# A change to a kernel

A Trainium2 kernel in raw Bass. Each change is traced through the code before it is run; then its result is given, and at the end why.

## The kernel

This version passes the check below. Parts that the changes do not touch are left out, as marked.

~~~python
from contextlib import ExitStack
import concourse.bass as bass
from concourse import mybir
ALU = mybir.AluOpType
ACT = mybir.ActivationFunctionType
AX = mybir.AxisListType
F32 = mybir.dt.float32
F32R = mybir.dt.float32r
U32 = mybir.dt.uint32
P = 128
BLK = 512
TPB = BLK // P
EPS = 1e-5
def build_kernel(nc, d, out):
    S, D = d["L0_attn_h_t"].shape[1:]
    NT = S // P
    NB = S // BLK
    C = d["L0_attn_W_DQ"].shape[1]
    H = d["L0_attn_W_QR"].shape[1] // C
# ... lines 20 to 22 left out
    SCALE = float(DK + C) ** -0.5
    assert D == P and DK == P and NT == 16 and H == 8 and C == 32
    ctx = ExitStack()
    with ctx:
        def sb(name, shape, dt=F32):
            return ctx.enter_context(nc.sbuf_tensor(name, shape, dt))
        def sem(name):
            return ctx.enter_context(nc.semaphore(name))
        ps = ctx.enter_context(nc.psum_tensor("ps", [P, 8, BLK], F32))
        X = sb("X", [P, NT, D])
        ident = sb("ident", [P, P])
        ones_row = sb("ones_row", [1, P])
        mhalf = sb("mhalf", [P, TPB])
        E = d["L0_ffn_gate_w"].shape[0]
        BN = d["L0_ffn_down_w"].shape[1]
        A = d["L1_attn_W_anchor"].shape[0]
        H1 = d["L1_attn_W_out"].shape[1] // A
        HP = H1 // 2
        M1 = d["L1_ffn_w_g"].shape[2]
        CH = E * M1 // P
# ... lines 43 to 47 left out
        up0_b = sb("up0_b", [E, D])
        emb = sb("emb", [P, 2 * HP, D])
        anchor = sb("anchor", [A, A])
# ... lines 51 to 59 stand in the diff
        mv = sb("mv", [P, 2, TPB, 2])
        rstd = sb("rstd", [P, 2, TPB])
        vare = sb("vare", [P, 2, TPB])
        ua = sb("ua", [P, NT, H * C])
        ld_l0, ld_l1a, ld_l1f = sem("ld_l0"), sem("ld_l1a"), sem("ld_l1f")
        attn = ctx.enter_context(ExitStack())
        def sb(name, shape, dt=F32, stack=attn):
            return stack.enter_context(nc.sbuf_tensor(name, shape, dt))
# ... lines 68 to 78 left out
        def sb(name, shape, dt=F32, stack=folding):
            return stack.enter_context(nc.sbuf_tensor(name, shape, dt))
# ... lines 81 to 98 left out
        hn = sb("hn", [P, 2, TPB, D])
        hT = sb("hT", [P, 2, BLK])
# ... lines 101 to 120 left out
        with nc.Block() as block:
            @block.sync
            def _(sp):
                x_v = d["L0_attn_h_t"].rearrange("a (t p) d -> p (a t) d", p=P)
                for b in range(NB):
                    sp.dma_start(X[:, b * TPB:(b + 1) * TPB, :], x_v[:, b * TPB:(b + 1) * TPB, :]).then_inc(ld_x[b], 16)
                for r in (0, BN):
                    sp.dma_start(down0[r:r + BN, :, :], d["L0_ffn_down_w"].rearrange("e c d -> c e d")).then_inc(ld_l0, 16)
                    with nc.allow_non_contiguous_dma("8 x 64 words"):
                        sp.dma_start(down0_b[r:r + BN, :], d["L0_ffn_down_b"].rearrange("e c -> c e")).then_inc(ld_l0, 16)
                sp.dma_start(gate0[:, :], d["L0_ffn_gate_w"]).then_inc(ld_l0, 16)
                sp.dma_start(up0[:, :, :], d["L0_ffn_up_w"].rearrange("e d c -> d e c")).then_inc(ld_l0, 16)
                sp.dma_start(up0_b[:, :], d["L0_ffn_up_b"]).then_inc(ld_l0, 16)
                sp.dma_start(emb[:, :, :], d["L1_attn_W_emb"].rearrange("(t p) d -> p t d", p=P)).then_inc(ld_l1a, 16)
# ... lines 135 to 144 stand in the diff
            @block.scalar
            def _(act):
                def load(dst, src):
# ... lines 148 to 201 left out
            def _(pool):
# ... lines 203 to 236 left out
            def _(dve):
# ... lines 238 to 264 left out
                for b in range(NB):
# ... lines 266 to 276 left out
                    cols = slice(b * BLK, (b + 1) * BLK)
# ... lines 278 to 284 left out
            def _(pe):
# ... lines 286 to 337 left out
        def sb(name, shape, dt=F32):
            return attn.enter_context(nc.sbuf_tensor(name, shape, dt))
# ... lines 340 to 368 left out
        with nc.Block() as block:
            @block.gpsimd
            def _(pool):
                def weights(h):
                    for part, w in enumerate((wa_hi, wa_lo)):
                        pool.tensor_copy(w_head[:, part, :], w[:, bass.ds(h, 1), :].rearrange("p a c -> p (a c)")).then_inc(s_wh, 1)
                def low(g, b4):
                    pool.wait_ge(s_phi, g + 1)
                    pool.tensor_tensor(p_lo[:, b4, :], p32[:, b4 % 2, :], p_hi[:, b4, :].bitcast(F32),
                                       ALU.subtract).then_inc(s_plo_pool, 1)
                def head(h):
                    for k in range(NB):
                        for p in ON_POOL:
                            low(PAIRS * (4 * h + k) + p, p % 4)
                        if k == 1:
                            pool.wait_ge(s_qps, 4 * h + 4)
                            weights(h + 1)
                weights(0)
                head(0)
                with pool.Fori(1, H) as h:
                    head(h)
            @block.tensor
            def _(pe):
                def query(n, k, head):
                    bank = 7 - k % 2
                    pe.wait_ge(s_wh, 2 * (head + 1))
                    cols = cq[:, k * BLK:(k + 1) * BLK]
# ... lines 396 to 408 left out
                def shift(n, k):
                    bank = 6 + k % 2
# ... lines 411 to 441 left out
                def head(h, h0):
                    for k in range(NB):
                        n = 4 * h + k
                        for slot in range(PAIRS):
# ... lines 446 to 455 left out
                            for j in range(2):
                                cols = slice((2 * slot + j) * P, (2 * slot + j + 1) * P)
# ... lines 458 to 488 left out
            def _(act):
# ... lines 490 to 503 left out
                def head(h, h0):
                    for k in range(NB):
                        n = 4 * h + k
                        for slot in range(PAIRS):
# ... lines 508 to 526 left out
                            act.activation(p32[:, slot % 2, :], sc_ps[slot % 2].rearrange("p a n -> p (a n)"), ACT.Exp,
                                           scale=SCALE).then_inc(s_exp, 1)
# ... lines 529 to 542 left out
            def _(dve):
# ... lines 544 to 590 left out
                normalise(NBLK - 2, 2, H - 1)
                normalise(NBLK - 1, 3, H - 1)
        attn.close()
# ... lines 594 to 610 stand in the diff
                for i in range(TPB):
                    dve.bn_stats(stats[:, b % 2, i, :], X[:, TPB * b + i, :]).then_inc(s["st"], 1)
                for i in range(TPB):
                    dve.wait_ge(s["st"], TPB * b + i + 1)
                    dve.bn_aggr(mv[:, b % 2, i, :], stats[:, b % 2, i, :]).then_inc(s["mv"], 1)
            def on_gpsimd(pool, b):
# ... lines 617 to 619 left out
                pool.tensor_scalar(vare[:, b % 2, :], mv[:, b % 2, :, 1], EPS, None, ALU.add).then_inc(s["ve"], 1)
                pool.wait_ge(s["ve"], b + 1)
                pool.tensor_tensor(rstd[:, b % 2, :], vare[:, b % 2, :], mhalf[:, :], ALU.pow).then_inc(s["rstd"], 1)
            def on_vector(dve, b):
                dve.wait_ge(s["rstd"], b + 1)
                for i in range(TPB):
                    t = TPB * b + i
                    dve.tensor_scalar(hn[:, t, :], X[:, t, :], mv[:, b % 2, i, 0:1], rstd[:, b % 2, i:i + 1],
                                      ALU.subtract, ALU.mult).then_inc(s["hn"], 1)
            def on_tensor(pe, b, bank):
                pe.wait_ge(s["hn"], TPB * (b + 1))
                for i in range(TPB):
                    last = pe.transpose(ps[:, bank, i * P:(i + 1) * P], hn[:, TPB * b + i, :], ident[:, :])
# ... lines 633 to 644 stand in the diff
                pool.memset(anchors2[:, :], 0.0).then_inc(s_c2, 1)
                pool.wait_ge(s_c2, 1)
                pool.memset(mean_col[:, :], 1.0 / S).then_inc(s_c2, 1)
                pool.wait_ge(s_c2, 2)
                pool.iota(iota8[:, :], [[1, E]], base=0, channel_multiplier=0,
                          allow_small_or_imprecise_dtypes=True).then_inc(s_c2, 1)
# ... lines 651 to 656 stand in the diff
                    if b >= 1:
                        pe.wait_ge(s_uaT, 2 * b)
                    for m in range(2):
                        for i in range(TPB):
                            last = pe.transpose(ps[:, m, i * P:(i + 1) * P], ua[:, TPB * b + i, m * P:(m + 1) * P], ident[:, :])
# ... lines 662 to 684 left out
                for half in range(2):
                    for q in range(4):
                        hp = 4 * half + q
                        last = pe.matmul(ps[:, 4 + half, q * P:(q + 1) * P], emb[:, hp, :], anchors2[:, :], start=True, stop=True)
                    last.then_inc(s_wa_ps, 1)
                pe.wait_ge(ln0["hT"], 1)
                ln0_pe(pe, 1, 3)
# ... lines 692 to 698 stand in the diff
                        last = pe.matmul(ps[:, bank, q * P:(q + 1) * P], emb[rows, HP + h // 2, :], w_oT[rows, h // 2, :],
                                         start=True, stop=True)
                    last.then_inc(s_wv_ps, 1)
# ... lines 702 to 705 left out
            def _(act):
                def out_block(b):
                    for m in range(2):
                        act.wait_ge(s_uaT_ps, 2 * b + m + 1)
                        if b >= 1:
                            act.wait_ge(s_o_ps, b)
                        act.copy(uaT[:, m, :], ps[:, m, :]).then_inc(s_uaT, 1)
                out_block(0)
                out_block(1)
                act.wait_ge(s_an_ps, 1)
                act.wait_ge(s_c2, 1)
                act.copy(anchors2[0:A, 0:A], ps[0:A, 4, 0:A]).then_inc(s_an, 1)
                act.copy(anchors2[A:P, A:P], ps[0:A, 4, 0:A]).then_inc(s_an, 1)
                act.copy(gate0T[:, :], ps[:, 4, P:P + E]).then_inc(s_an, 1)
                act.wait_ge(s_an_ps, 2)
                for m in range(2):
                    act.copy(w_oT[:, 4 * m:4 * (m + 1), :], ps[:, 5 + m, :].rearrange("p (h n) -> p h n", h=4)).then_inc(s_an, 1)
                out_block(2)
                ln0_act(act, 0, 3)
# ... lines 725 to 731 stand in the diff
                    act.copy(w_v[:, bass.ds(8 * (r // 2) + r % 2, 4, step=2), :], ps[:, (6, 7, 4, 5)[r], :].rearrange("p (h n) -> p h n", h=4)).then_inc(s_wv, 1)
                ln0_act(act, 2, 3)
                ln0_act(act, 3, 3)
            @block.vector
            def _(dve):
                for b in range(NB):
                    dve.wait_ge(s_o_ps, b + 1)
                    xb = X[:, TPB * b:TPB * (b + 1), :]
# ... lines 740 to 748 stand in the diff
        g1 = sb("g1", [1, 8])
        coef = sb("coef", [P, 4, E])
# ... lines 751 to 759 left out
        sel_uT = sb("sel_uT", [P, D])
        hid0 = sb("hid0", [P, 2, BLK])
# ... lines 762 to 768 stand in the diff
            def _(pe):
                for t in range(NT):
                    last = pe.matmul(ps[:, 0, 0:1], hn[:, t, :], mean_col[:, :], start=(t == 0), stop=(t == NT - 1))
# ... lines 772 to 777 left out
                pe.wait_ge(s_sel, 2)
                pe.transpose(ps[:, 4, 0:P], sel_d[:, :], ident[:, :]).then_inc(s_selT_ps, 1)
# ... lines 780 to 785 stand in the diff
                            pe.wait_ge(s_h0, b - 1)
                        pe.matmul(ps[:, b % 2, :], sel_dT[:, :], hT[:, b * BLK:(b + 1) * BLK], start=True, stop=True).then_inc(s_h0_ps, 1)
                    if b >= 1:
                        pe.wait_ge(s_h0, b)
                        if b >= 2:
                            pe.wait_ge(s_x2, b - 1)
                        for i in range(TPB):
                            o = ps[:, 6, i * P:(i + 1) * P]
# ... lines 794 to 803 stand in the diff
                act.copy(pooled[:, :], ps[:, 0, 0:1]).then_inc(s_pooled, 1)
                act.wait_ge(s_gv, 1)
                act.activation(g8[:, EXPD, :], ps[0:1, 1, 0:E], ACT.Exp, bias=g1[:, 0:1], accum_out=g1[:, 1:2]).then_inc(s_ge, 1)
                act.wait_ge(s_cf_ps, 1)
                act.copy(coef[:, :, :], ps[:, 2, 0:4 * E].rearrange("p (a e) -> p a e", a=4)).then_inc(s_cfd, 1)
                act.copy(pick[0:BN, :], ps[0:BN, 2, 0:E]).then_inc(s_cfd, 1)
                act.copy(pick[BN:P, :], ps[BN:P, 2, E:2 * E]).then_inc(s_cfd, 1)
                act.wait_ge(s_cf_ps, 2)
                act.copy(gb[:, :], ps[0:E, 3, 0:P]).then_inc(s_cfd, 1)
                act.wait_ge(s_selT_ps, 1)
                act.copy(sel_dT[:, :], ps[:, 4, 0:P]).then_inc(s_selT, 1)
                act.wait_ge(s_selT_ps, 2)
                act.copy(sel_uT[:, :], ps[:, 5, 0:P]).then_inc(s_selT, 1)
                act.wait_ge(s_sel, 6)
                for b in range(NB):
                    act.wait_ge(s_h0_ps, b + 1)
                    if b >= 2:
# ... lines 821 to 829 stand in the diff
            def _(dve):
                done = [0]
# ... lines 832 to 862 left out
                dve.tensor_reduce(sel_b[:, :], tmp_b[:, :], AX.X, ALU.add).then_inc(s_sel, 1)
                for b in range(NB):
                    dve.wait_ge(s_y0_ps, b + 1)
# ... lines 866 to 924 stand in the diff
                    rows = slice((h % 2) * A, (h % 2 + 1) * A)
                    hp = h // 2
                    last = pe.matmul(ps[rows, hp // 4, (hp % 4) * P:(hp % 4 + 1) * P], yT[:, h * A:(h + 1) * A], w_v[:, h, :],
# ... lines 928 to 930 left out
                for b in range(NB):
                    if b >= 2:
                        pe.wait_ge(s_x3, b - 1)
                    for i in range(TPB):
                        o = ps[:, 2 + b % 2, i * P:(i + 1) * P]
                        for hp in range(HP):
                            pe.matmul(o, pT[:, hp, b * BLK + i * P:b * BLK + (i + 1) * P], zz[:, hp, :], start=(hp == 0), stop=False)
# ... lines 938 to 947 stand in the diff
                for t in range(NT + 2):
                    if t < NT:
# ... lines 950 to 976 stand in the diff
            @block.vector
            def _(dve):
                for t in range(NT + 1):
                    if t < NT:
                        sc = ps[:, 2 * (t % 2):2 * (t % 2) + 2, :].rearrange("p m (h a) -> p (m h) a", a=A)
                        dve.wait_ge(s_ls, t + 1)
                        dve.tensor_reduce(tmax[:, t % 2, :], sc, AX.X, ALU.max).then_inc(s_tm, 1)
# ... lines 984 to 1001 stand in the diff
                dve.tensor_scalar(asum[:, 2, :], asum[:, 1, :], FMAX, None, ALU.is_le).then_inc(s_as, 1)
                dve.wait_ge(s_as, 3)
                dve.scalar_tensor_tensor(out=asum[:, 3, :], in0=asum[:, 1, :], scalar=FMAX, in1=asum[:, 2, :],
                                         op0=ALU.min, op1=ALU.mult).then_inc(s_as, 1)
                dve.wait_ge(s_as, 4)
                dve.wait_ge(s_z_ps, 1)
                for m in range(2):
                    dve.tensor_tensor(zz[:, 4 * m:4 * (m + 1), :], ps[:, m, :].rearrange("p (h n) -> p h n", h=4),
                                      asum[:, 3, 4 * m:4 * (m + 1)].unsqueeze(2).to_broadcast([P, 4, D]), ALU.mult).then_inc(s_z, 1)
                for b in range(NB):
                    dve.wait_ge(s_o1_ps, b + 1)
                    xb = X[:, TPB * b:TPB * (b + 1), :]
# ... lines 1014 to 1019 stand in the diff
        sc1 = sb("sc1", [P, NT, E])
        top1 = sb("top1", [P, NT, E])
        idx1 = sb("idx1", [P, NT, E], U32)
        idf1 = sb("idf1", [P, NT, E])
        pd = sb("pd", [P, 4, NT])
        eq = sb("eq", [P, 4, NT, E])
        gw = sb("gw", [P, NT, E])
        gT = sb("gT", [40, S], F32R)
        gTf = sb("gTf", [E, S])
        spread_f = sb("spread_f", [40, E, M1])
        spread = sb("spread", [40, E, M1], F32R)
# ... lines 1031 to 1040 stand in the diff
                pool.memset(spread_f[:, :, :], 1.0).then_inc(s_sp, 1)
                pool.wait_ge(s_sp, 1)
                for n, r in enumerate((0, 32)):
                    v = spread_f[r:r + (32 if r == 0 else E), :, :]
                    pool.affine_select(out=v, in_=v, compare_op=ALU.is_equal, fill=0.0, base=0,
                                       pattern=[[-1, E], [0, M1]], channel_multiplier=1).then_inc(s_sp, 1)
                    pool.wait_ge(s_sp, 2 + n)
# ... lines 1048 to 1105 stand in the diff
                def step(ins):
                    ins.then_inc(s_d1, 1)
                    done[0] += 1
                    dve.wait_ge(s_d1, done[0])
# ... lines 1110 to 1123 left out
                for k, p in ((0, 3), (1, 2)):
                    step(dve.tensor_tensor(eq[:, k, :, :], io, idf1[:, :, k:k + 1].to_broadcast([P, NT, E]), ALU.is_equal))
                    step(dve.tensor_tensor(eq[:, 2 + k, :, :], eq[:, k, :, :], pd[:, p, :].unsqueeze(2).to_broadcast([P, NT, E]), ALU.mult))
                step(dve.tensor_tensor(gw[:, :, :], eq[:, 2, :, :], eq[:, 3, :, :], ALU.add))
                for b in range(NB):
                    cols = slice(b * BLK, (b + 1) * BLK)
# ... lines 1130 to 1136 stand in the diff
                        dve.wait_ge(s_hid, n - 1)
                    dve.tensor_tensor(prod[:, n % 2, :], ps[:, 2 + n % 2, :], act_g[:, n % 2, :], ALU.mult).then_inc(s_pr1, 1)
# ... lines 1139 to 1151 stand in the diff
                for b in range(NB):
                    sp.wait_ge(s_x4, b + 1)
                    sp.dma_start(out_v[:, TPB * b:TPB * (b + 1), :], X[:, TPB * b:TPB * (b + 1), :]).then_inc(s_out, 16)
                sp.wait_ge(s_out, 16 * NB)
# ... lines 1156 to 1173 left out
    for i, (shape, dtype) in enumerate(_OUTS):
# ... lines 1175 to 1180 left out
~~~

## The check

Each version is built for the chip and then run in the instruction-level simulator with its race detector on. The run must end, and the outputs must be finite and agree with the reference within bounds. A version can fail by a data race, a semaphore race, a deadlock, NaN or inf, wrong values, a read of memory that it has not written, or a refusal by the build. The simulator fills memory that was never written with NaN and refuses most reads of bytes that still belong to an earlier tile.

## Change 1, to the kernel above

~~~diff
--- before.py
+++ after.py
@@ -51,9 +51,6 @@
         w_out = sb("w_out", [P, H1 * A])
         b_out = sb("b_out", [1, D])
         gate1 = sb("gate1", [P, E])
-        w_g = sb("w_g", [P, E, M1])
-        w_u = sb("w_u", [P, E, M1])
-        w_d = sb("w_d", [P, CH, D])
         g_w = sb("g_w", [P, 2, D])
         g_b = sb("g_b", [1, D])
         stats = sb("stats", [P, 2, TPB, 6])
@@ -135,10 +132,6 @@
                 sp.dma_start(anchor[:, :], d["L1_attn_W_anchor"]).then_inc(ld_l1a, 16)
                 sp.dma_start(w_out[:, :], d["L1_attn_W_out"]).then_inc(ld_l1a, 16)
                 sp.dma_start(b_out[:, :], d["L1_attn_b_out"].rearrange("(a n) -> a n", a=1)).then_inc(ld_l1a, 16)
-                sp.dma_start(gate1[:, :], d["L1_ffn_w_gate"]).then_inc(ld_l1f, 16)
-                sp.dma_start(w_g[:, :, :], d["L1_ffn_w_g"].rearrange("e d m -> d e m")).then_inc(ld_l1f, 16)
-                sp.dma_start(w_u[:, :, :], d["L1_ffn_w_u"].rearrange("e d m -> d e m")).then_inc(ld_l1f, 16)
-                sp.dma_start(w_d[:, :, :], d["L1_ffn_w_d"].rearrange("e m d -> (e m) d").rearrange("(c p) d -> p c d", p=P)).then_inc(ld_l1f, 16)
                 sp.wait_ge(s_sqe, NB)
                 sp.dma_start(sq_dram.ap().rearrange("(h s) -> h s", h=H + 1), sq[:, :].bitcast(F32)).then_inc(s_sqd, 16)
                 sp.wait_ge(s_sqd, 16)
@@ -594,17 +587,28 @@
         def sb(name, shape, dt=F32):
             return ctx.enter_context(nc.sbuf_tensor(name, shape, dt))
         hn = sb("hn_rows", [P, NT, D])
-        hT = sb("hT_cols", [P, S])
+        hT_hi = sb("hT_hi", [P, S], F32R)
+        hT_lo = sb("hT_lo", [P, S], F32R)
         uaT = sb("uaT", [P, 2, BLK])
         anchors2 = sb("anchors2", [P, P])
-        w_a = sb("w_a", [P, H1 * A])
+        w_a_hi = sb("w_a_hi", [P, H1 * A], F32R)
+        w_a_lo = sb("w_a_lo", [P, H1 * A], F32R)
+        w_hi = [sb(f"w_hi{n}", [P, E * M1], F32R) for n in range(3)]
+        w_lo = [sb(f"w_lo{n}", [P, E * M1], F32R) for n in range(3)]
+        gate1_hi = sb("gate1_hi", [P, E], F32R)
+        gate1_lo = sb("gate1_lo", [P, E], F32R)
         w_oT = sb("w_oT", [P, HP, D])
         w_v = sb("w_v", [P, H1, D])
         gate0T = sb("gate0T", [P, E])
         mean_col = sb("mean_col", [P, 1])
         iota8 = sb("iota8", [P, E])
-        def layernorm(tag, wait_x):
-            names = ("st", "mv", "ve", "rstd", "hn", "ps", "hT")
+        early = ctx.enter_context(ExitStack())
+        def sb(name, shape, dt=F32):
+            return early.enter_context(nc.sbuf_tensor(name, shape, dt))
+        hT = sb("hT_whole", [P, S])
+        w_raw = [sb(f"w_raw{n}", [P, E * M1]) for n in range(3)]
+        def layernorm(tag, wait_x, whole):
+            names = ("st", "mv", "ve", "rstd", "hn", "ps", "hT", "lo")
             s = {n: sem(f"s_{tag}_{n}") for n in names}
             def on_vector_stats(dve, b):
                 wait_x(dve, b)
@@ -633,12 +637,17 @@
                 last.then_inc(s["ps"], 1)
             def on_scalar(act, b, bank):
                 act.wait_ge(s["ps"], b + 1)
-                act.copy(hT[:, b * BLK:(b + 1) * BLK], ps[:, bank, :]).then_inc(s["hT"], 1)
-            return s, on_vector_stats, on_gpsimd, on_vector, on_tensor, on_scalar
+                act.copy((hT if whole else hT_hi)[:, b * BLK:(b + 1) * BLK], ps[:, bank, :]).then_inc(s["hT"], 1)
+            def on_vector_lo(dve, b, bank):
+                cols = slice(b * BLK, (b + 1) * BLK)
+                dve.wait_ge(s["hT"], b + 1)
+                dve.tensor_tensor(hT_lo[:, cols], ps[:, bank, :], hT_hi[:, cols].bitcast(F32), ALU.subtract).then_inc(s["lo"], 1)
+            return s, on_vector_stats, on_gpsimd, on_vector, on_tensor, on_scalar, on_vector_lo
         s_uaT_ps, s_uaT, s_o_ps, s_x1 = sem("s_uaT_ps"), sem("s_uaT"), sem("s_o_ps"), sem("s_x1")
         s_c2, s_an_ps, s_an, s_wa_ps, s_wa2 = sem("s_c2"), sem("s_an_ps"), sem("s_an"), sem("s_wa_ps"), sem("s_wa2")
         s_wv_ps, s_wv, s_g0_ps, s_g0 = sem("s_wv_ps"), sem("s_wv"), sem("s_g0_ps"), sem("s_g0")
-        ln0, ln0_stats, ln0_pool, ln0_norm, ln0_pe, ln0_act = layernorm("ln0", lambda dve, b: dve.wait_ge(s_x1, b + 1))
+        ln0, ln0_stats, ln0_pool, ln0_norm, ln0_pe, ln0_act, _ = layernorm("ln0", lambda dve, b: dve.wait_ge(s_x1, b + 1), True)
+        s_wsp, s_wa_lo = sem("s_wsp"), sem("s_wa_lo")
         with nc.Block() as block:
             @block.gpsimd
             def _(pool):
@@ -651,6 +660,14 @@
                 pool.wait_ge(s_c2, 3)
                 for b in range(NB):
                     ln0_pool(pool, b)
+            @block.sync
+            def _(sp):
+                for n, name in enumerate(("w_g", "w_u")):
+                    sp.dma_start(w_raw[n][:, :].rearrange("p (e m) -> p e m", e=E),
+                                 d[f"L1_ffn_{name}"].rearrange("e d m -> d e m")).then_inc(ld_l1f, 16)
+                sp.dma_start(w_raw[2][:, :].rearrange("p (c n) -> p c n", c=CH),
+                             d["L1_ffn_w_d"].rearrange("e m d -> (e m) d").rearrange("(c p) d -> p c d", p=P)).then_inc(ld_l1f, 16)
+                sp.dma_start(gate1[:, :], d["L1_ffn_w_gate"]).then_inc(ld_l1f, 16)
             @block.tensor
             def _(pe):
                 def out_block(b):
@@ -692,7 +709,7 @@
                 for r in range(4):
                     bank = (6, 7, 4, 5)[r]
                     if r >= 2:
-                        pe.wait_ge(s_wa2, r - 1)
+                        pe.wait_ge(s_wa_lo, r - 1)
                     for q in range(4):
                         h = 8 * (r // 2) + 2 * q + r % 2
                         rows = slice((h % 2) * A, (h % 2 + 1) * A)
@@ -725,7 +742,7 @@
                 out_block(3)
                 for m in range(2):
                     act.wait_ge(s_wa_ps, m + 1)
-                    act.copy(w_a[:, m * BLK:(m + 1) * BLK], ps[:, 4 + m, :]).then_inc(s_wa2, 1)
+                    act.copy(w_a_hi[:, m * BLK:(m + 1) * BLK], ps[:, 4 + m, :]).then_inc(s_wa2, 1)
                 ln0_act(act, 1, 3)
                 for r in range(4):
                     act.wait_ge(s_wv_ps, r + 1)
@@ -740,9 +757,10 @@
                     dve.tensor_tensor(xb, ps[:, 2, :].rearrange("p (i n) -> p i n", i=TPB), xb, ALU.add).then_inc(s_x1, 1)
                     ln0_stats(dve, b)
                     ln0_norm(dve, b)
-        picks = ctx.enter_context(ExitStack())
-        def sb(name, shape, dt=F32):
-            return picks.enter_context(nc.sbuf_tensor(name, shape, dt))
+                for m in range(2):
+                    cols = slice(m * BLK, (m + 1) * BLK)
+                    dve.wait_ge(s_wa2, m + 1)
+                    dve.tensor_tensor(w_a_lo[:, cols], ps[:, 4 + m, :], w_a_hi[:, cols].bitcast(F32), ALU.subtract).then_inc(s_wa_lo, 1)
         pooled = sb("pooled", [P, 1])
         g8 = sb("g8", [1, 12, E])
         gi = sb("gi", [1, E], U32)
@@ -762,7 +780,7 @@
         s_pool_ps, s_pooled, s_lg, s_gv, s_ge = sem("s_pool_ps"), sem("s_pooled"), sem("s_lg"), sem("s_gv"), sem("s_ge")
         s_cf_ps, s_cfd, s_sel, s_selT_ps, s_selT = sem("s_cf_ps"), sem("s_cfd"), sem("s_sel"), sem("s_selT_ps"), sem("s_selT")
         s_h0_ps, s_h0, s_y0_ps, s_x2 = sem("s_h0_ps"), sem("s_h0"), sem("s_y0_ps"), sem("s_x2")
-        ln1, ln1_stats, ln1_pool, ln1_norm, ln1_pe, ln1_act = layernorm("ln1", lambda dve, b: dve.wait_ge(s_x2, b + 1))
+        ln1, ln1_stats, ln1_pool, ln1_norm, ln1_pe, ln1_act, ln1_lo = layernorm("ln1", lambda dve, b: dve.wait_ge(s_x2, b + 1), False)
         LOGIT, EXPD, PROB, TOP, IDX, OH0, OH1, CW0, CW1, GW = range(10)
         with nc.Block() as block:
             @block.tensor
@@ -780,6 +798,10 @@
                 pe.wait_ge(s_sel, 4)
                 pe.transpose(ps[:, 5, 0:P], sel_u[:, :], ident[:, :]).then_inc(s_selT_ps, 1)
                 pe.wait_ge(s_selT, 2)
+                def ln1_block(b):
+                    if b >= 2:
+                        pe.wait_ge(ln1["lo"], b - 1)
+                    ln1_pe(pe, b, 4 + b % 2)
                 for b in range(NB + 1):
                     if b < NB:
                         if b >= 2:
@@ -794,10 +816,9 @@
                             pe.matmul(o, hid0[:, (b - 1) % 2, i * P:(i + 1) * P], sel_uT[:, :], start=True, stop=False)
                             last = pe.matmul(o, gb[:, :], up0_b[:, :], start=False, stop=True)
                         last.then_inc(s_y0_ps, 1)
-                for b in range(NB):
-                    if b >= 1:
-                        pe.wait_ge(ln1["hT"], b)
-                    ln1_pe(pe, b, 7)
+                    if b >= 2:
+                        ln1_block(b - 2)
+                ln1_block(NB - 1)
             @block.scalar
             def _(act):
                 act.wait_ge(s_pool_ps, 1)
@@ -821,9 +842,15 @@
                         act.wait_ge(s_y0_ps, b - 1)
                     act.activation(hid0[:, b % 2, :], ps[:, b % 2, :], ACT.Gelu, bias=sel_b[:, :]).then_inc(s_h0, 1)
                 for b in range(NB):
-                    ln1_act(act, b, 7)
+                    ln1_act(act, b, 4 + b % 2)
             @block.gpsimd
             def _(pool):
+                pool.wait_ge(ld_l1f, 16 * 4)
+                for n, (hi, lo, raw) in enumerate(((gate1_hi, gate1_lo, gate1), *zip(w_hi, w_lo, w_raw))):
+                    pool.tensor_copy(hi[:, :], raw[:, :]).then_inc(s_wsp, 1)
+                    pool.wait_ge(s_wsp, 2 * n + 1)
+                    pool.tensor_tensor(lo[:, :], raw[:, :], hi[:, :].bitcast(F32), ALU.subtract).then_inc(s_wsp, 1)
+                    pool.wait_ge(s_wsp, 2 * n + 2)
                 for b in range(NB):
                     ln1_pool(pool, b)
             @block.vector
@@ -866,59 +893,55 @@
                     xb = X[:, TPB * b:TPB * (b + 1), :]
                     dve.tensor_tensor(xb, ps[:, 6, :].rearrange("p (i n) -> p i n", i=TPB), xb, ALU.add).then_inc(s_x2, 1)
                     ln1_stats(dve, b)
-                    if b == 0:
-                        dve.wait_ge(s_h0_ps, NB)
                     ln1_norm(dve, b)
-        picks.close()
+                    if b >= 1:
+                        ln1_lo(dve, b - 1, 4 + (b - 1) % 2)
+                ln1_lo(dve, NB - 1, 4 + (NB - 1) % 2)
+        early.close()
         late = ctx.enter_context(ExitStack())
         def sb(name, shape, dt=F32):
             return late.enter_context(nc.sbuf_tensor(name, shape, dt))
         pT = sb("pT", [P, HP, S])
-        cen = sb("cen", [P, 2, H1, A])
-        prb = sb("prb", [P, 2, H1, A])
+        cen = emb[:, :, :].rearrange("p (b t) d -> p b (t d)", b=2).rearrange("p b (h a) -> p b h a", a=A)
+        prb = ua[:, 0:NT // 2, :].rearrange("p (b t) d -> p b (t d)", b=2).rearrange("p b (h a) -> p b h a", a=A)
         nrm = sb("nrm", [P, 3, H1, A])
         tmax = sb("tmax", [P, 2, H1])
         tsum = sb("tsum", [P, 2, H1])
         trec = sb("trec", [P, 2, H1])
-        ones_col = sb("ones_col", [P, 1])
-        yT = sb("yT", [P, H1 * A])
-        zz = sb("zz", [P, HP, D])
+        yT, zz = w_out, w_oT
         asum = sb("asum", [P, 4, HP])
+        apart = sb("apart", [P, HP, NT])
         SCALE1 = float(A) ** -0.5
         FMAX = 3.4028234663852886e38
         s_ls, s_tm, s_cen, s_pr = sem("s_ls"), sem("s_tm"), sem("s_cen"), sem("s_pr")
         s_ts, s_tr, s_nr, s_y_ps, s_pT_ps, s_pT = sem("s_ts"), sem("s_tr"), sem("s_nr"), sem("s_y_ps"), sem("s_pT_ps"), sem("s_pT")
         s_yT, s_as, s_z_ps, s_z, s_o1_ps, s_x3, s_oc = sem("s_yT"), sem("s_as"), sem("s_z_ps"), sem("s_z"), sem("s_o1_ps"), sem("s_x3"), sem("s_oc")
-        ln2, ln2_stats, ln2_pool, ln2_norm, ln2_pe, ln2_act = layernorm("ln2", lambda dve, b: dve.wait_ge(s_x3, b + 1))
+        ln2, ln2_stats, ln2_pool, ln2_norm, ln2_pe, ln2_act, ln2_lo = layernorm("ln2", lambda dve, b: dve.wait_ge(s_x3, b + 1), False)
         with nc.Block() as block:
             @block.tensor
             def _(pe):
-                pe.wait_ge(s_oc, 1)
                 for t in range(NT + 2):
                     if t < NT:
                         if t >= 2:
                             pe.wait_ge(s_cen, t - 1)
-                        for m in range(2):
-                            last = pe.matmul(ps[:, 2 * (t % 2) + m, :], hT[:, t * P:(t + 1) * P], w_a[:, m * BLK:(m + 1) * BLK],
-                                             start=True, stop=True)
+                        for x, (h_part, w_part) in enumerate(((hT_hi, w_a_hi), (hT_hi, w_a_lo), (hT_lo, w_a_hi))):
+                            for m in range(2):
+                                last = pe.matmul(ps[:, 2 * (t % 2) + m, :], h_part[:, t * P:(t + 1) * P],
+                                                 w_part[:, m * BLK:(m + 1) * BLK], start=(x == 0), stop=(x == 2))
                         last.then_inc(s_ls, 1)
                     if t >= 2:
                         u = t - 2
                         pe.wait_ge(s_nr, u + 1)
                         pu = nrm[:, u % 3, :, :].rearrange("p h a -> p (h a)")
                         for m in range(2):
-                            if 2 * u + m >= 1:
-                                pe.wait_ge(s_pT, 2 * u + m)
+                            if u >= 1:
+                                pe.wait_ge(s_pT, HP * (u - 1) + 4 * (m + 1))
                             for q in range(4):
                                 c0 = (4 * m + q) * P
-                                last = pe.transpose(ps[:, 6, q * P:(q + 1) * P], pu[:, c0:c0 + P], ident[:, :])
+                                last = pe.transpose(ps[:, 6 + m, q * P:(q + 1) * P], pu[:, c0:c0 + P], ident[:, :])
                             last.then_inc(s_pT_ps, 1)
-                            pe.matmul(ps[:, 4 + m, :], hn[:, u, :], pu[:, m * BLK:(m + 1) * BLK], start=(u == 0),
-                                      stop=(u == NT - 1))
-                            for q in range(4):
-                                hp = 4 * m + q
-                                last = pe.matmul(ps[:, 7, hp:hp + 1], pu[:, hp * P:(hp + 1) * P], ones_col[:, :],
-                                                 start=(u == 0 and hp == 0), stop=(u == NT - 1), skip_group_check=True)
+                            last = pe.matmul(ps[:, 4 + m, :], hn[:, u, :], pu[:, m * BLK:(m + 1) * BLK], start=(u == 0),
+                                             stop=(u == NT - 1))
                         last.then_inc(s_y_ps, 1)
                 pe.wait_ge(s_yT, 2)
                 for h in range(H1):
@@ -938,10 +961,10 @@
                         last = pe.matmul(o, ones_row[:, :], b_out[:, :], start=False, stop=True)
                     last.then_inc(s_o1_ps, 1)
                     if b >= 1:
-                        if b >= 2:
-                            pe.wait_ge(ln2["hT"], b - 1)
-                        ln2_pe(pe, b - 1, 5)
-                pe.wait_ge(ln2["hT"], 3)
+                        if b >= 3:
+                            pe.wait_ge(ln2["lo"], b - 2)
+                        ln2_pe(pe, b - 1, 4 + (b - 1) % 2)
+                pe.wait_ge(ln2["lo"], 2)
                 ln2_pe(pe, 3, 5)
             @block.scalar
             def _(act):
@@ -950,27 +973,26 @@
                         act.wait_ge(s_cen, t + 1)
                         if t >= 2:
                             act.wait_ge(s_nr, t - 1)
-                        act.activation(prb[:, t % 2, :, :], cen[:, t % 2, :, :], ACT.Exp, scale=SCALE1).then_inc(s_pr, 1)
+                        act.activation(prb[:, t % 2], cen[:, t % 2], ACT.Exp, scale=SCALE1).then_inc(s_pr, 1)
                     if t >= 2:
                         u = t - 2
                         for m in range(2):
                             act.wait_ge(s_pT_ps, 2 * u + m + 1)
-                            act.copy(pT[:, 4 * m:4 * (m + 1), u * P:(u + 1) * P],
-                                     ps[:, 6, :].rearrange("p (h s) -> p h s", h=4)).then_inc(s_pT, 1)
+                            for q in range(4):
+                                act.activation(pT[:, 4 * m + q, u * P:(u + 1) * P], ps[:, 6 + m, q * P:(q + 1) * P],
+                                               ACT.Copy, accum_out=apart[:, 4 * m + q, u:u + 1]).then_inc(s_pT, 1)
                 act.wait_ge(s_y_ps, NT)
                 for m in range(2):
                     act.copy(yT[:, m * BLK:(m + 1) * BLK], ps[:, 4 + m, :]).then_inc(s_yT, 1)
                 for b in range(NB):
-                    ln2_act(act, b, 5)
+                    ln2_act(act, b, 4 + b % 2)
             @block.gpsimd
             def _(pool):
-                pool.memset(ones_col[:, :], 1.0).then_inc(s_oc, 1)
-                pool.wait_ge(s_oc, 1)
                 for t in range(NT):
                     pool.wait_ge(s_tr, t + 1)
                     if t >= 3:
                         pool.wait_ge(s_y_ps, t - 2)
-                    pool.tensor_tensor(nrm[:, t % 3, :, :], prb[:, t % 2, :, :],
+                    pool.tensor_tensor(nrm[:, t % 3, :, :], prb[:, t % 2],
                                        trec[:, t % 2, :].unsqueeze(2).to_broadcast([P, H1, A]), ALU.mult).then_inc(s_nr, 1)
                 for b in range(NB):
                     ln2_pool(pool, b)
@@ -984,18 +1006,18 @@
                         dve.wait_ge(s_tm, t + 1)
                         if t >= 2:
                             dve.wait_ge(s_pr, t - 1)
-                        dve.tensor_tensor(cen[:, t % 2, :, :], sc, tmax[:, t % 2, :].unsqueeze(2).to_broadcast([P, H1, A]),
+                        dve.tensor_tensor(cen[:, t % 2], sc, tmax[:, t % 2, :].unsqueeze(2).to_broadcast([P, H1, A]),
                                           ALU.subtract).then_inc(s_cen, 1)
                     if t >= 1:
                         u = t - 1
                         dve.wait_ge(s_pr, u + 1)
-                        dve.tensor_reduce(tsum[:, u % 2, :], prb[:, u % 2, :, :], AX.X, ALU.add).then_inc(s_ts, 1)
+                        dve.tensor_reduce(tsum[:, u % 2, :], prb[:, u % 2], AX.X, ALU.add).then_inc(s_ts, 1)
                         dve.wait_ge(s_ts, u + 1)
                         if u >= 2:
                             dve.wait_ge(s_nr, u - 1)
                         dve.reciprocal(trec[:, u % 2, :], tsum[:, u % 2, :]).then_inc(s_tr, 1)
-                dve.wait_ge(s_y_ps, NT)
-                dve.tensor_copy(asum[:, 0, :], ps[:, 7, 0:HP]).then_inc(s_as, 1)
+                dve.wait_ge(s_pT, HP * NT)
+                dve.tensor_reduce(asum[:, 0, :], apart[:, :, :], AX.X, ALU.add).then_inc(s_as, 1)
                 dve.wait_ge(s_as, 1)
                 dve.reciprocal(asum[:, 1, :], asum[:, 0, :]).then_inc(s_as, 1)
                 dve.wait_ge(s_as, 2)
@@ -1014,6 +1036,9 @@
                     dve.tensor_tensor(xb, ps[:, 2 + b % 2, :].rearrange("p (i n) -> p i n", i=TPB), xb, ALU.add).then_inc(s_x3, 1)
                     ln2_stats(dve, b)
                     ln2_norm(dve, b)
+                    if b >= 1:
+                        ln2_lo(dve, b - 1, 4 + (b - 1) % 2)
+                ln2_lo(dve, NB - 1, 5)
         late.close()
         def sb(name, shape, dt=F32):
             return ctx.enter_context(nc.sbuf_tensor(name, shape, dt))
@@ -1031,10 +1056,16 @@
         act_g = sb("act_g", [P, 2, BLK])
         prod = sb("prod", [P, 2, BLK])
         hid = sb("hid", [P, 2, BLK])
-        s_gtl, s_sc1, s_d1, s_e1, s_gt_ps, s_gt, s_sp = sem("s_gtl"), sem("s_sc1"), sem("s_d1"), sem("s_e1"), sem("s_gt_ps"), sem("s_gt"), sem("s_sp")
-        s_gp, s_up, s_bp, s_sil, s_pr1, s_hid, s_dn, s_x4, s_out = (sem(n) for n in ("s_gp", "s_up", "s_bp", "s_sil", "s_pr1", "s_hid", "s_dn", "s_x4", "s_out"))
-        w_gf, w_uf, sp_f = (w[:, :, :].rearrange("p e m -> p (e m)") for w in (w_g, w_u, spread))
+        hid_hi = sb("hid_hi", [P, 4, BLK], F32R)
+        hid_lo = sb("hid_lo", [P, 4, BLK], F32R)
+        y_T = sb("y_T", [P, BLK])
+        s_sc1, s_d1, s_e1, s_gt_ps, s_gt, s_gtl, s_sp = (sem(n) for n in ("s_sc1", "s_d1", "s_e1", "s_gt_ps", "s_gt", "s_gtl", "s_sp"))
+        s_gp, s_up, s_bp, s_sil, s_pr1, s_hid, s_hhi, s_hlo = (sem(n) for n in ("s_gp", "s_up", "s_bp", "s_sil", "s_pr1", "s_hid", "s_hhi", "s_hlo"))
+        s_dn, s_yT1, s_yt_ps, s_x4, s_out = (sem(n) for n in ("s_dn", "s_yT1", "s_yt_ps", "s_x4", "s_out"))
+        sp_f = spread[:, :, :].rearrange("p e m -> p (e m)")
         NS = NB * CH
+        DLAG = 3
+        GLAG = 2
         with nc.Block() as block:
             @block.gpsimd
             def _(pool):
@@ -1048,58 +1079,105 @@
                 pool.tensor_copy(spread[:, :, :], spread_f[:, :, :]).then_inc(s_sp, 1)
                 pool.wait_ge(s_sp, 4)
                 pool.memset(gT[:, :].bitcast(F32), 0.0).then_inc(s_sp, 1)
+                pool.wait_ge(s_sp, 5)
+                for n in range(NS):
+                    pool.wait_ge(s_hhi, n + 1)
+                    if n >= 4:
+                        pool.wait_ge(s_dn, n - 3)
+                    pool.tensor_tensor(hid_lo[:, n % 4, :], hid[:, n % 2, :], hid_hi[:, n % 4, :].bitcast(F32),
+                                       ALU.subtract).then_inc(s_hlo, 1)
             @block.tensor
             def _(pe):
-                pe.wait_ge(ld_l1f, 16 * 4)
+                def split(out_ps, w, x_hi, x_lo, start=True, stop=True):
+                    pe.matmul(out_ps, w[0], x_hi, start=start, stop=False)
+                    pe.matmul(out_ps, w[1], x_hi, start=False, stop=False)
+                    return pe.matmul(out_ps, w[0], x_lo, start=False, stop=stop)
+                def gates(n):
+                    b, c = n // CH, n % CH
+                    if n >= 2:
+                        pe.wait_ge(s_hid, n - 1)
+                    pe.matmul(ps[:, 4 + n % 2, :], sp_f[:, c * P:(c + 1) * P], gT[:, b * BLK:(b + 1) * BLK],
+                              start=True, stop=True).then_inc(s_bp, 1)
                 for t in range(NT):
-                    last = pe.matmul(ps[:, 0, t * E:(t + 1) * E], hT[:, t * P:(t + 1) * P], gate1[:, :], start=True, stop=True)
+                    cols = slice(t * P, (t + 1) * P)
+                    o = ps[:, 6, t * E:(t + 1) * E]
+                    pe.matmul(o, hT_hi[:, cols], gate1_hi[:, :], start=True, stop=False)
+                    pe.matmul(o, hT_hi[:, cols], gate1_lo[:, :], start=False, stop=False)
+                    last = pe.matmul(o, hT_lo[:, cols], gate1_hi[:, :], start=False, stop=True)
                 last.then_inc(s_sc1, 1)
-                pe.wait_ge(s_d1, 12)
-                for b in range(NB):
-                    for i in range(TPB):
-                        last = pe.transpose(ps[0:E, 1 + b, i * P:(i + 1) * P], gw[:, TPB * b + i, :], ident[:, :])
-                    last.then_inc(s_gt_ps, 1)
-                pe.wait_ge(s_sp, 5)
-                pe.wait_ge(s_gtl, NB)
-                for n in range(NS + 1):
+                for n in range(NS + DLAG):
                     if n < NS:
                         b, c = n // CH, n % CH
-                        cols = slice(b * BLK, (b + 1) * BLK)
+                        cols, part = slice(b * BLK, (b + 1) * BLK), slice(c * P, (c + 1) * P)
                         if n >= 2:
                             pe.wait_ge(s_sil, n - 1)
-                        pe.matmul(ps[:, n % 2, :], w_gf[:, c * P:(c + 1) * P], hT[:, cols], start=True, stop=True).then_inc(s_gp, 1)
+                        split(ps[:, n % 2, :], (w_hi[0][:, part], w_lo[0][:, part]), hT_hi[:, cols], hT_lo[:, cols]).then_inc(s_gp, 1)
                         if n >= 2:
                             pe.wait_ge(s_pr1, n - 1)
-                        pe.matmul(ps[:, 2 + n % 2, :], w_uf[:, c * P:(c + 1) * P], hT[:, cols], start=True, stop=True).then_inc(s_up, 1)
-                        if n >= 2:
-                            pe.wait_ge(s_hid, n - 1)
-                        pe.matmul(ps[:, 4 + n % 2, :], sp_f[:, c * P:(c + 1) * P], gT[:, cols], start=True, stop=True).then_inc(s_bp, 1)
-                    if n >= 1:
-                        b, c = (n - 1) // CH, (n - 1) % CH
-                        pe.wait_ge(s_hid, n)
-                        if c == 0 and b >= 2:
-                            pe.wait_ge(s_x4, b - 1)
-                        for i in range(TPB):
-                            last = pe.matmul(ps[:, 6 + b % 2, i * P:(i + 1) * P], hid[:, (n - 1) % 2, i * P:(i + 1) * P], w_d[:, c, :],
-                                             start=(c == 0 and i == 0), stop=(c == CH - 1), skip_group_check=True)
-                        last.then_inc(s_dn, 1)
+                        split(ps[:, 2 + n % 2, :], (w_hi[1][:, part], w_lo[1][:, part]), hT_hi[:, cols], hT_lo[:, cols]).then_inc(s_up, 1)
+                        if n == GLAG - 1:
+                            pe.wait_ge(s_d1, 12)
+                            for q in range(NB):
+                                if q >= 1:
+                                    pe.wait_ge(s_gtl, q)
+                                for i in range(TPB):
+                                    last = pe.transpose(ps[0:E, 7, i * P:(i + 1) * P], gw[:, TPB * q + i, :], ident[:, :])
+                                last.then_inc(s_gt_ps, 1)
+                            pe.wait_ge(s_gtl, NB)
+                            for q in range(GLAG):
+                                gates(q)
+                        if n >= GLAG:
+                            gates(n)
+                    if n >= DLAG:
+                        u = n - DLAG
+                        b, c = u // CH, u % CH
+                        part = slice(c * P, (c + 1) * P)
+                        pe.wait_ge(s_hlo, u + 1)
+                        if c == 0 and b >= 1:
+                            pe.wait_ge(s_yT1, b)
+                        split(ps[:, 6, :], (w_hi[2][:, part], w_lo[2][:, part]), hid_hi[:, u % 4, :], hid_lo[:, u % 4, :],
+                              start=(c == 0), stop=(c == CH - 1)).then_inc(s_dn, 1)
+                        if c == 1 and b >= 1 or u == NS - 1:
+                            o = b if u == NS - 1 else b - 1
+                            pe.wait_ge(s_yT1, o + 1)
+                            if o >= 1:
+                                pe.wait_ge(s_x4, o)
+                            for i in range(TPB):
+                                last = pe.transpose(ps[:, 7, i * P:(i + 1) * P], y_T[:, i * P:(i + 1) * P], ident[:, :])
+                            last.then_inc(s_yt_ps, 1)
             @block.scalar
             def _(act):
                 act.wait_ge(s_sc1, 1)
-                act.copy(sc1[:, :, :], ps[:, 0, 0:NT * E].rearrange("p (t e) -> p t e", t=NT)).then_inc(s_e1, 1)
+                act.copy(sc1[:, :, :], ps[:, 6, 0:NT * E].rearrange("p (t e) -> p t e", t=NT)).then_inc(s_e1, 1)
                 act.wait_ge(s_d1, 4)
                 act.activation(pd[:, 1, :], pd[:, 0, :], ACT.Exp).then_inc(s_e1, 1)
-                act.wait_ge(s_sp, 5)
-                for b in range(NB):
-                    cols = slice(b * BLK, (b + 1) * BLK)
-                    act.wait_ge(s_gt_ps, b + 1)
-                    act.copy(gTf[:, cols], ps[0:E, 1 + b, :]).then_inc(s_gt, 1)
-                    act.copy(gT[0:E, cols], ps[0:E, 1 + b, :]).then_inc(s_gt, 1)
-                for n in range(NS):
+                def silu(n):
                     act.wait_ge(s_gp, n + 1)
                     if n >= 2:
                         act.wait_ge(s_pr1, n - 1)
                     act.activation(act_g[:, n % 2, :], ps[:, n % 2, :], ACT.Silu).then_inc(s_sil, 1)
+                for n in range(GLAG):
+                    silu(n)
+                act.wait_ge(s_sp, 5)
+                for b in range(NB):
+                    cols = slice(b * BLK, (b + 1) * BLK)
+                    act.wait_ge(s_gt_ps, b + 1)
+                    act.copy(gTf[:, cols], ps[0:E, 7, :]).then_inc(s_gt, 1)
+                    act.copy(gT[0:E, cols], ps[0:E, 7, :]).then_inc(s_gt, 1)
+                for n in range(GLAG, NS + 2):
+                    u = n - 2
+                    act.wait_ge(s_hid, u + 1)
+                    if u >= 4:
+                        act.wait_ge(s_dn, u - 3)
+                    act.copy(hid_hi[:, u % 4, :], hid[:, u % 2, :]).then_inc(s_hhi, 1)
+                    if n < NS:
+                        silu(n)
+                    if u % CH == 0 and u >= CH or u == NS - 1:
+                        o = u // CH if u == NS - 1 else u // CH - 1
+                        act.wait_ge(s_dn, CH * (o + 1))
+                        if o >= 1:
+                            act.wait_ge(s_yt_ps, o)
+                        act.copy(y_T[:, :], ps[:, 6, :]).then_inc(s_yT1, 1)
             @block.vector
             def _(dve):
                 done = [0]
@@ -1130,7 +1208,6 @@
                     dve.wait_ge(s_gt, 2 * (b + 1))
                     dve.tensor_tensor(gT[32:32 + E, cols], gTf[:, cols], gT[0:E, cols].bitcast(F32), ALU.subtract).then_inc(s_gtl, 1)
                 for n in range(NS):
-                    b, c = n // CH, n % CH
                     dve.wait_ge(s_up, n + 1)
                     dve.wait_ge(s_sil, n + 1)
                     if n >= 2:
@@ -1139,13 +1216,13 @@
                     dve.wait_ge(s_pr1, n + 1)
                     dve.wait_ge(s_bp, n + 1)
                     if n >= 2:
-                        dve.wait_ge(s_dn, n - 1)
+                        dve.wait_ge(s_hlo, n - 1)
                     dve.tensor_tensor(hid[:, n % 2, :], ps[:, 4 + n % 2, :], prod[:, n % 2, :], ALU.mult).then_inc(s_hid, 1)
-                    if c == 1 and b >= 1 or n == NS - 1:
-                        o = b if n == NS - 1 else b - 1
-                        dve.wait_ge(s_dn, CH * (o + 1))
+                    if n % CH == 8 and n > CH or n == NS - 1:
+                        o = n // CH if n == NS - 1 else n // CH - 1
+                        dve.wait_ge(s_yt_ps, o + 1)
                         xb = X[:, TPB * o:TPB * (o + 1), :]
-                        dve.tensor_tensor(xb, ps[:, 6 + o % 2, :].rearrange("p (i n) -> p i n", i=TPB), xb, ALU.add).then_inc(s_x4, 1)
+                        dve.tensor_tensor(xb, ps[:, 7, :].rearrange("p (i n) -> p i n", i=TPB), xb, ALU.add).then_inc(s_x4, 1)
             @block.sync
             def _(sp):
                 out_v = out.rearrange("a (t p) d -> p (a t) d", p=P)
~~~

### Trace

1. Hunks in order.
- `w_g`, `w_u`, `w_d` and the four sync loads on `ld_l1f`, `gate1`'s among them, leave the first block.
- New `hT_hi/lo`, `w_a_hi/lo`, `w_hi/lo`, `gate1_hi/lo`; a stack `early` holds `hT_whole`, `w_raw` and the former `picks` tiles; `layernorm` gains `whole` and semaphore `lo`.
- ln0 block: sync loads into `w_raw`; `w_a_lo` made from banks 4 and 5; PE waits `s_wa_lo`.
- ln1 block: transposes in banks 4/5, interleaved; Pool splits weights; the wait on `s_h0_ps` goes.
- Attention: `cen`, `prb`, `yT`, `zz` alias `emb`, `ua`, `w_out`, `w_oT`; transposes in banks 6 and 7; sums go to `apart`.
- Last block: three-matmul splits, `hid_hi/lo` with four slots, `y_T`, bank 6 accumulation, bank 7 transposes, DLAG 3, GLAG 2.

2. Loads. Four DMAs each add 16 to `ld_l1f`; Pool waits for `16 * 4`, the whole total, so no partial count can satisfy it. `w_raw` has its bytes from `early`, entered after `attn.close()`. Pool writes `hi`, waits `2 * n + 1`, writes `lo`, waits `2 * n + 2`: 1,2 then 3,4 up to 8. Both operands are in SBUF. The last block's PE wait on `ld_l1f` is gone, but PE no longer reads raw weights. Closed.

3. ln0 block. ACT copies bank `4 + m` to `w_a_hi` (`s_wa2`), then DVE subtracts it out of the same bank (`s_wa_lo`). PE r=2 overwrites bank 4 after `s_wa_lo` 1, r=3 bank 5 after 2. Can DVE reach this? It first finishes `ln0_norm` for b=3, needing `s_o_ps` 4. PE's calls of `out_block` are partly left out, but ACT runs `out_block(3)` before it copies `w_a_hi`, and `ln0_norm` needs only Pool and DVE. The printed lines give no cycle. `hT` is `hT_whole` when the closures run, as `whole` is True.

4. ln1 block, schedule by hand. PE b=2 issues y0 for block 1, then `ln1_block(0)` needs `hn` 4, given by DVE b=0. DVE b=1 does x2, norm(1), then lo(0), waiting `hT` 1. ACT gives that after all four Gelus; Gelu 3 needs `s_h0_ps` 4 from PE b=3, which waits `s_h0` 2. PE b=3 then waits `s_h0` 3 and `s_x2` 2, and DVE raises x2 to 2 before lo(0). PE b=4: `s_x2` 3; `ln1_block(2)` waits lo 1, `ln1_block(3)` waits lo 2, the latter raised in DVE b=2. It ends.

5. Did the removed `dve.wait_ge(s_h0_ps, NB)` protect anything now? The old ln1 overwrote `hT`, which the h0 matmuls read. ln1 now writes `hT_hi` and `hT_lo`; h0 reads `hT_whole`. `hn` is read before by the pooling matmuls, which precede y0 on PE, and the Trainium skill's tensor-engine page says matmuls complete in program order; DVE waits `s_y0_ps`. Banks 4/5 held the selector transposes, read before `s_selT` 2. Closed.

6. Aliases. `emb` is 16 x 128 = 2048 words: two slots of 16 x 64. `ua[:, 0:8, :]` is 8 x 256 = 2048 words: the same. Their last readers, the `emb` matmuls and the `ua` transposes, are in the ln0 block. `w_out` is 1024 wide like the old `yT`; `w_oT` is 8 x 128 like the old `zz`, and its w_v reads are in the ln0 block too. Nothing printed later reads the old contents.

7. Attention loop. The three terms use banks `2*(t%2)+m`, with start at x=0 and stop at x=2; the interleaved groups are in different banks, so no start clears another's bits. Transposes: u=0 does not wait; u=1, m=0 waits `s_pT` 4, m=1 waits 8; u=15 waits 116 and 120. Eight increments per tile agree. Each `apart[:, hp, u]` is written once, 128 in all, and DVE waits `HP * NT` = 128 before reducing. The sum over tokens per partition is what the ones matmul gave. A final wait before z on the old count might be suspected, but z rests on `s_yT`, which ACT raises after its pT copies, and DVE's `zz` writes follow `s_pT` 128.

8. ln2. b=3 uses bank 4 after lo 1, the final call bank 5 after lo 2. DVE raises lo 1 in b=1, lo 2 in b=2, and neither needs the final transpose. Bank 4/5 sums were read before `s_yT` 2. Each PSUM subtract has one PSUM input.

9. Space in the attention block. CH needs a value: weight tiles are `E*M1` words. `n % CH == 8` can only fire with CH above 8; CH 16 means M1 256 and 8192 bytes per tile. Bytes: tiles before `attn` about 48240 (`X` 8192, `emb` 8192, `ua` 16384, `w_out` 4096, `down0` 4096 and small ones). After, for M1 256: `hn`, `hT_hi`, `hT_lo` 24576, `uaT` 4096, `w_a` parts 8192, six weights 49152, `w_oT` 4096, `w_v` 8192, the rest about 640: 98948. Late: `pT` 65536, `nrm` 12288, small 1024. Total for M1 256 about 226036 of 229376 active bytes. The Trainium skill's SBUF page leaves about 208 KiB after the DMA scratch. Yet with M1=256 the old version sums by the same lines to about 213,000, right at that limit, and it builds; so the estimate or M1=256 is likely too high. With M1=128 space is ample but CH is 8 and the x4 branch would fire only at the end, so PE's `s_x4` wait would hang. The left-out shapes do not settle M1; the literal 8 speaks for a CH above 8.

10. Last block, start. Logits use bank 6, ACT reads it. PE n=0,1 issue gate and up before waiting `s_d1` 12; ACT does silu 0 and 1 before its gT copies. Bank 7 transposes for q wait `s_gtl` q, which follows both ACT copies. Removed `s_sp` 5 on PE: ACT waits it before writing `gT`, and gates follow `s_gtl` NB, so spread is ordered.

11. Middle, counted with CH taken as 16. `hid(n)` waits `s_hlo` n-1, thus Pool finished slot n%2, and Pool had waited `s_hhi`. `hid_hi/lo` slot u%4 waits `s_dn` u-3. At u=16: PE n=18 raises `s_dn` 16; ACT copies `y_T`; PE n=19 waits `s_yT1` 1 before restarting bank 6; n=20 (c=1) transposes to bank 7; DVE n=24 reads it for block 0. PE b=2, c=1 waits `s_x4` 1, already given at n=24. ACT's next `y_T` write waits `s_yt_ps` 1. With CH 16, DVE n=40, 56 and 63 would take blocks 1, 2, 3.

12. End. With CH still taken as 16, PE u=63 raises `s_dn` 64; ACT at n=65 copies `y_T` after `s_yt_ps` 3; PE waits `s_yT1` 4, `s_x4` 3 (n=56); DVE gets `s_yt_ps` 4. Shapes: `w_hi[2]` part [P,D] against [P,BLK] gives [D,BLK], transposed to tokens. Closed.

13. Weighing. No ordering fault stands. The riskiest new access is the restart of bank 6, closed by `pe.wait_ge(s_yT1, b)`. Open remainders are the tight space and CH. The forecast is a pass.

Verdict before the run: it passes the check (chance of passing: 77 in 100).

### Result

The version passed the check.

## Why change 1 passed

A near version deadlocked:

~~~text
DeadlockException: Deadlock detected!
simulate(): machine quiescent with 56 timeline(s) still parked — deadlock:
  core 0 I-3520: parked on SemWait { wait: SyncWait { sync_type: semaphore, id: 195, ant_name: Some("s_x2"), wait_mode: sem_ge_imm, wait_value: Some(3), wait_reg: None }, receive_overhead_ns: 29 }
  core 0 I-3578: parked on SemWait { wait: SyncWait { sync_type: semaphore, id: 201, ant_name: Some("s_ln1_ps"), wait_mode: sem_ge_imm, wait_value: Some(1), wait_reg: None }, receive_overhead_ns: 8 }
[cut]
~~~

From that version to this one:

~~~diff
--- before.py
+++ after.py
@@ -799,4 +799,8 @@
                 pe.transpose(ps[:, 5, 0:P], sel_u[:, :], ident[:, :]).then_inc(s_selT_ps, 1)
                 pe.wait_ge(s_selT, 2)
+                def ln1_block(b):
+                    if b >= 2:
+                        pe.wait_ge(ln1["lo"], b - 1)
+                    ln1_pe(pe, b, 4 + b % 2)
                 for b in range(NB + 1):
                     if b < NB:
@@ -813,8 +817,7 @@
                             last = pe.matmul(o, gb[:, :], up0_b[:, :], start=False, stop=True)
                         last.then_inc(s_y0_ps, 1)
-                for b in range(NB):
                     if b >= 2:
-                        pe.wait_ge(ln1["lo"], b - 1)
-                    ln1_pe(pe, b, 4 + b % 2)
+                        ln1_block(b - 2)
+                ln1_block(NB - 1)
             @block.scalar
             def _(act):
~~~

The tightest place is the second layernorm, where the tensor queue and the vector queue wait on each other. The vector loop runs `ln1_lo(dve, b - 1, 4 + (b - 1) % 2)` inside the loop that raises `s_x2`. That step waits `ln1["hT"]`, which the scalar engine raises only after `ln1_pe` for the same block.

In the near version all four `ln1_pe` calls stood after the y0 loop. At b = 4 the tensor queue waits `pe.wait_ge(s_x2, b - 1)`, value 3. The vector engine raises `s_x2` to 2 and then sits in `ln1_lo` for block 0, so 3 never comes. The message shows two waits of that ring: one instruction parked on `s_x2` at 3, another on `s_ln1_ps` at 1, the scalar engine's wait for the first transposes. The vector engine's own wait is not in the printed part; the code gives it.

Here `ln1_block(b - 2)` runs inside the loop. Block 0 is transposed at b = 2, block 1 at b = 3, before the wait for 3. The `lo` waits inside `ln1_block` also resolve: block 2 needs `lo` 1 and block 3 needs `lo` 2. The rule comes from the code: each queue runs in order, so a wait must not precede, on its queue, work that its increment needs.

On a chip. No chip run of this version is shown, and a pass in the simulator leaves that open.

The trace in hindsight. The forecast was right. Step 4 decided it: it walks the tensor queue through b = 2 to 4 and the vector queue through b = 0 to 2, and finds `s_x2` at 2 before `ln1_lo` for block 0, with that block's transposes already issued. Step 13 named another access, the restart of bank 6, as riskiest; the near version's failure was at the place of step 4.

Step 3 rested partly on the omitted `out_block` lines, and step 9 on an unprinted `M1` and on omitted allocations, so its byte totals are an estimate. The pass settles these doubts for this checker: the ln0 block ends, the tiles fit and the last block ends. With CH = 8, `n % CH == 8` never holds, so step 9's reading that CH exceeds 8 agrees with the result.

To carry over. When one engine's loop gains a wait on a result that another engine's queue produces later, walk both queues in order and check that the producing work is issued before any wait that needs the loop's next increment.
